# A change to a kernel

A Trainium2 kernel in Tile for eight cores. Each change is traced through the code before it is run; then its result is given, and at the end why.

## The inputs

From the reference program:

~~~python
kernel_name = 'mk_seq_postln_d1_jaxref_r8_814f01'
~~~

The reference program's inputs, by name, type and shape, before any split over the cores:

~~~text
L0_attn_x: bfloat16 [16, 512, 128]
L0_attn_Wq: bfloat16 [128, 1024]
L0_attn_Wk: bfloat16 [128, 1024]
L0_attn_Wv: bfloat16 [128, 1024]
L0_attn_Wg: bfloat16 [128, 1024]
L0_attn_Wo: bfloat16 [1024, 128]
L0_ffn_lin0_w: bfloat16 [128, 128]
L0_ffn_lin0_b: bfloat16 [128]
L0_ffn_swi1_w1: bfloat16 [128, 128]
L0_ffn_swi1_b1: bfloat16 [128]
L0_ffn_swi1_w2: bfloat16 [128, 128]
L0_ffn_swi1_b2: bfloat16 [128]
L0_ffn_gate_w: bfloat16 [8, 128]
L0_ffn_exp_w1: bfloat16 [8, 128, 128]
L0_ffn_exp_w3: bfloat16 [8, 128, 128]
L0_ffn_exp_w2: bfloat16 [8, 128, 128]
L0_ffn_sh_w1: bfloat16 [128, 256]
L0_ffn_sh_w3: bfloat16 [128, 256]
L0_ffn_sh_w2: bfloat16 [256, 128]
L0_ffn_lin1_w: bfloat16 [128, 128]
L0_ffn_lin1_b: bfloat16 [128]
L0_ffn_swi2_w1: bfloat16 [128, 128]
L0_ffn_swi2_b1: bfloat16 [128]
L0_ffn_swi2_w2: bfloat16 [128, 128]
L0_ffn_swi2_b2: bfloat16 [128]
~~~

## The kernel

This version passes the check below.

~~~python
import numpy as np
import ml_dtypes
import concourse.bass as bass
from concourse import mybir
BF = mybir.dt.bfloat16
FH = mybir.dt.float16
F32 = mybir.dt.float32
U16 = mybir.dt.uint16
ALU = mybir.AluOpType
AF = mybir.ActivationFunctionType
T = 512
D = 128
H = 8
G = 4
NC = 4
NE = 8
CORES = ("core_a", "core_b", "hbm")
LOW = (1, 2, 4, 8, 16)
def input_shard_spec():
    return {"L0_attn_x": (CORES, None, None)}
def _tables():
    p = np.arange(128)
    ident = np.eye(128, dtype=np.float32)
    place = np.zeros((128, 4, 128), np.float32)
    for j in range(4):
        place[32 * j:32 * j + 32, j, 32 * j:32 * j + 32] = np.eye(32)
    diag = np.tile(np.eye(32, dtype=np.float32), (4, 1))
    bf = np.concatenate([ident, place.reshape(128, 512), diag], axis=1).astype(ml_dtypes.bfloat16)
    masks = np.zeros((128, len(LOW), 16), np.uint16)
    s = p % 32
    for li, h in enumerate(LOW):
        for j in range(16):
            blk = j // h
            masks[:, li, j] = (s // (2 * h) == blk) & (s % (2 * h) < h)
    return bf, masks.reshape(128, -1)
def kernel(tc, ins, outs):
    nc = tc.nc
    out = outs[0]
    V, S, P, Y = nc.vector, nc.scalar, nc.gpsimd, nc.sync
    MM = nc.tensor.matmul
    tab_bf, tab_m = _tables()
    d_bf = nc.inline_tensor(tab_bf, name="tab_bf")
    d_m = nc.inline_tensor(tab_m, name="tab_m")
    from contextlib import ExitStack
    with ExitStack() as es:
        cp = es.enter_context(tc.sbuf_pool(name="const", bufs=1))
        wp = es.enter_context(tc.sbuf_pool(name="work", bufs=2))
        pp = es.enter_context(tc.psum_pool(name="ps", bufs=2))
        xt = cp.tile([128, 2, NC, D], BF, name="xt")
        xin = ins["L0_attn_x"]
        def load_x(s):
            Y.dma_start(out=xt[:, s], in_=xin[s].rearrange("(c p) d -> p c d", p=128))
        load_x(0)
        tb = cp.tile([128, 128 + 512 + 32], BF, name="tb")
        S.dma_start(out=tb[:], in_=d_bf[:, :])
        mk = cp.tile([128, len(LOW), 16], U16, name="mk")
        ident = tb[:, 0:128]
        place = tb[:, 128:640].rearrange("p (j m) -> p j m", j=4)
        dmask = tb[:, 640:672]
        def load(name, eng, shape=None, pat=None, **kw):
            ap = ins[name]
            if pat:
                src = ap.rearrange(pat, **kw)
            else:
                src = ap[tuple(slice(None) for _ in ap.shape)]
            t = cp.tile(list(src.shape), BF, name="w_" + name)
            eng.dma_start(out=t[:], in_=src)
            return t
        wk = load("L0_attn_Wk", Y)
        wq = load("L0_attn_Wq", S)
        wg = load("L0_attn_Wg", Y)
        S.dma_start(out=mk[:].rearrange("p l j -> p (l j)"), in_=d_m[:, :])
        load_x(1)
        wv = load("L0_attn_Wv", Y)
        wo = load("L0_attn_Wo", S, pat="(h v) d -> v h d", v=128)
        lin0 = load("L0_ffn_lin0_w", Y)
        s1w1 = load("L0_ffn_swi1_w1", Y)
        s1w2 = load("L0_ffn_swi1_w2", Y)
        gw = load("L0_ffn_gate_w", Y)
        ew1 = load("L0_ffn_exp_w1", Y, pat="e d h -> d e h")
        ew3 = load("L0_ffn_exp_w3", Y, pat="e d h -> d e h")
        ew2 = load("L0_ffn_exp_w2", Y, pat="e h d -> h e d")
        shw1 = load("L0_ffn_sh_w1", Y)
        shw3 = load("L0_ffn_sh_w3", Y)
        shw2 = load("L0_ffn_sh_w2", Y, pat="(a h) d -> h a d", h=128)
        lin1 = load("L0_ffn_lin1_w", Y)
        s2w1 = load("L0_ffn_swi2_w1", Y)
        s2w2 = load("L0_ffn_swi2_w2", Y)
        bcol = cp.tile([128, 4], BF, name="bcol")
        for i, n in enumerate(("lin0_b", "swi1_b1", "swi1_b2", "lin1_b")):
            Y.dma_start(out=bcol[:, i:i + 1], in_=ins["L0_ffn_" + n].rearrange("(p o) -> p o", o=1))
        brow = cp.tile([1, 2, D], BF, name="brow")
        for i, n in enumerate(("swi2_b1", "swi2_b2")):
            Y.dma_start(out=brow[:, i, :], in_=ins["L0_ffn_" + n].rearrange("(o d) -> o d", o=1))
        ones = cp.tile([128, 128], BF, name="ones")
        V.memset(ones[:], 1.0)
        mhalf = cp.tile([128, 32], F32, name="mhalf")
        V.memset(mhalf[:], -0.5)
        bcf = cp.tile([128, 4], F32, name="bcf")
        S.activation(bcf[:, 0:1], mhalf[:, 0:1], AF.Sigmoid)
        xT = cp.tile([128, 2, T], BF, name="xT")
        def transpose_x(s):
            tp = pp.tile([128, T], BF, name="tp", tag="low", bufs=2)
            for c in range(NC):
                nc.tensor.transpose(tp[:, c * 128:(c + 1) * 128], xt[:, s, c, :], ident)
            V.tensor_copy(xT[:, s, :], tp[:])
        transpose_x(0)
        wvo = cp.tile([128, H, D], BF, name="wvo")
        def make_wvo():
            wvT = cp.tile([128, H, D], BF, name="wvT")
            for hh in range(2):
                tp = pp.tile([128, T], BF, name="tp", tag="low", bufs=2)
                for j in range(4):
                    h = hh * 4 + j
                    nc.tensor.transpose(tp[:, j * 128:(j + 1) * 128], wv[:, h * 128:(h + 1) * 128], ident)
                V.tensor_copy(wvT[:, hh * 4:hh * 4 + 4, :].rearrange("p h d -> p (h d)"), tp[:])
            for hh in range(2):
                ps = pp.tile([128, 4, D], F32, name="wvops", tag="A", bufs=2)
                for j in range(4):
                    MM(ps[:, j, :], wvT[:, hh * 4 + j, :], wo[:, hh * 4 + j, :], start=True, stop=True)
                V.tensor_copy(wvo[:, hh * 4:hh * 4 + 4, :], ps[:])
        def project(s, gr, st, first):
            q = wp.tile([128, T, G], BF, name="q", bufs=4)
            k = wp.tile([128, T, G], BF, name="k", bufs=4)
            al = wp.tile([128, T, G], FH, name="al", bufs=4)
            sqk = wp.tile([128, T, G], BF, name="sqk", bufs=3)
            sqq = wp.tile([128, T, G], BF, name="sqq", bufs=3)
            st.update(q=q, k=k, al=al, sqk=sqk, sqq=sqq)
            n = 0
            todo = [(k, wk, AF.Copy), (q, wq, AF.Copy), (al, wg, AF.Sigmoid)]
            if not first:
                todo = todo[2:] + todo[:2]
            for dst, w, f in todo:
                for j in range(G):
                    tag = "A" if first and n % 2 else "proj"
                    n += 1
                    ps = pp.tile([128, T], F32, name="proj", tag=tag, bufs=2)
                    h = gr * G + j
                    MM(ps[:], w[:, h * 128:(h + 1) * 128], xT[:, s, :], start=True, stop=True)
                    if first and dst is k:
                        V.tensor_copy(dst[:, :, j], ps[:])
                    else:
                        S.activation(dst[:, :, j], ps[:], f)
                        if not first and dst is not al:
                            S.activation((sqk if dst is k else sqq)[:, :, j], ps[:], AF.Square)
                    if j % 2:
                        yield
        def norms(st, x):
            sq = st["sq" + x]
            ps = pp.tile([128, NC, G], F32, name="ssps", tag="low", bufs=2)
            for c in range(NC):
                for g in range(G):
                    MM(ps[:, c, g:g + 1], sq[:, c * 128:(c + 1) * 128, g], ones[:, 0:1], start=True, stop=True)
            ss = wp.tile([128, NC, G], F32, name="ss" + x)
            V.tensor_scalar(ss[:], ps[:], 1e-24, None, ALU.max)
            r = wp.tile([128, NC, G], F32, name="r" + x)
            P.tensor_tensor(r[:].rearrange("p c g -> p (c g)"), ss[:].rearrange("p c g -> p (c g)"), mhalf[:, 0:NC * G], ALU.pow)
            st["r" + x] = r
        def obank(name, c, tags=("o", "proj")):
            tag = tags[c % 2]
            return pp.tile([128, G, D], F32, name=name, tag=tag, bufs=1 if tag == "o" else 2)
        def values(s, gr, st):
            v = wp.tile([128, NC, G, D], BF, name="v")
            st["v"] = v
            r = st["rk"]
            for c in range(NC):
                ps = obank("vps", c, ("o", "proj") if st["first"] else ("A", "A"))
                MM(ps[:], xT[:, s, c * 128:(c + 1) * 128], wvo[:, gr * G:(gr + 1) * G, :], start=True, stop=True)
                V.tensor_tensor(v[:, c], ps[:], r[:, c, :].unsqueeze(2).to_broadcast([128, G, D]), ALU.mult)
                yield
        def attend(st):
            q, k, al = st["q"], st["k"], st["al"]
            Q = wp.tile([128, T, G], BF, name="Q")
            pw = {1: al}
            for h in (2, 4, 8, 16, 32, 64, 128):
                pw[h] = wp.tile([128, T // h, G], FH, name="P%d" % h)
            ad = wp.tile([128, G, NC, 32], BF, name="ad")
            A = wp.tile([128, G, NC, 128], BF, name="A")
            off = wp.tile([128, G, 6, 128], BF, name="off")
            st.update(A=A, off=off)
            V.tensor_tensor(Q[:], q[:], al[:], ALU.mult)
            for h in (1, 2, 4, 8, 16, 32, 64):
                Pe = pw[h][:].rearrange("p (n two) g -> p n two g", two=2)
                P.tensor_tensor(pw[2 * h][:], Pe[:, :, 0, :], Pe[:, :, 1, :], ALU.mult)
            ps = pp.tile([128, G, NC, 32], F32, name="low0", tag="low", bufs=2)
            for g in range(G):
                for c in range(NC):
                    for j in range(4):
                        t0 = c * 128 + 32 * j
                        MM(ps[32 * j:32 * j + 32, g, c, :], k[:, t0:t0 + 32, g], q[:, t0:t0 + 32, g], start=True, stop=True,
                           tile_position=(0, 32 * j))
            V.tensor_tensor(ad[:].rearrange("p g c j -> p (g c) j"), ps[:].rearrange("p g c j -> p (g c) j"),
                            dmask.unsqueeze(1).to_broadcast([128, G * NC, 32]), ALU.mult)
            yield
            def up(h):
                Pe = pw[h][:].rearrange("p (n two) g -> p n two g", two=2)
                n = T // (2 * h)
                Qv = Q[:].rearrange("p (n two h) g -> p n two h g", two=2, h=h)
                Kv = k[:].rearrange("p (n two h) g -> p n two h g", two=2, h=h)
                q0 = {64: 1, 128: 1}.get(h, 0)
                k1 = {64: 3, 128: 1}.get(h, n)
                if h == 1:
                    V.tensor_tensor(Qv[:, :, 1, 0, :], Qv[:, :, 1, 0, :], Pe[:, :, 0, :], ALU.mult)
                    V.tensor_tensor(Kv[:, :, 0, 0, :], Kv[:, :, 0, 0, :], Pe[:, :, 1, :], ALU.mult)
                else:
                    V.tensor_tensor(Qv[:, q0:, 1, :, :], Qv[:, q0:, 1, :, :],
                                    Pe[:, q0:, 0, :].unsqueeze(2).to_broadcast([128, n - q0, h, G]), ALU.mult)
                    V.tensor_tensor(Kv[:, :k1, 0, :, :], Kv[:, :k1, 0, :, :],
                                    Pe[:, :k1, 1, :].unsqueeze(2).to_broadcast([128, k1, h, G]), ALU.mult)
            if st["first"]:
                P.tensor_tensor(st["sqq"][:], q[:], q[:], ALU.mult)
            for li, h in enumerate(LOW):
                ps = pp.tile([128, G, NC, 16], F32, name="low", tag="low", bufs=2)
                for g in range(G):
                    for c in range(NC):
                        for j in range(4):
                            t0 = c * 128 + 32 * j
                            rhs = Q[:, t0:t0 + 32, g].rearrange("p (n two h) -> p n two h", two=2, h=h)[:, :, 1, :]
                            MM(ps[32 * j:32 * j + 32, g, c, :], k[:, t0:t0 + 32, g], rhs, start=True, stop=True,
                               tile_position=(0, 32 * j))
                n = 16 // h
                adv = ad[:].rearrange("p g c (n two h) -> p (g c) n two h", two=2, h=h)[:, :, :, 1, :]
                V.copy_predicated(
                    adv,
                    mk[:, li, :].rearrange("p (n h) -> p n h", h=h).unsqueeze(1).to_broadcast([128, G * NC, n, h]),
                    ps[:].rearrange("p g c (n h) -> p (g c) n h", h=h))
                up(h)
                if h == 2:
                    norms(st, "k")
                if h == 8:
                    norms(st, "q")
                yield
            dg = []
            for g in range(G):
                ps = pp.tile([128, NC, 128], F32, name="Aps", tag="A", bufs=2)
                for j in range(4):
                    MM(ps[:, :, 32 * j:32 * j + 32], place[:, j, :], ad[:, g], start=(j == 0), stop=True, skip_group_check=True)
                dg.append(ps)
                for c in range(NC):
                    for b in (0, 64):
                        t0 = c * 128 + b
                        MM(ps[b:b + 32, c, b + 32:b + 64], k[:, t0:t0 + 32, g], Q[:, t0 + 32:t0 + 64, g], start=False, stop=True,
                           tile_position=(0, b), skip_group_check=True)
                S.activation(A[:, g], ps[:], AF.Copy)
            up(32)
            yield
            for g2 in range(2):
                ps = pp.tile([128, 2, NC, 64], F32, name="A64", tag="A", bufs=2)
                for gg in range(2):
                    g = g2 * 2 + gg
                    for c in range(NC):
                        t0 = c * 128
                        MM(ps[0:64, gg, c, :], k[:, t0:t0 + 64, g], Q[:, t0 + 64:t0 + 128, g], start=True, stop=True)
                S.activation(A[0:64, 2 * g2:2 * g2 + 2, :, 64:128], ps[0:64], AF.Copy)
            up(64)
            yield
            for g2 in range(2):
                ps = pp.tile([128, 2, 2, 128], F32, name="o128", tag="A", bufs=2)
                for gg in range(2):
                    g = g2 * 2 + gg
                    for b in range(2):
                        t0 = b * 256
                        MM(ps[:, gg, b, :], k[:, t0:t0 + 128, g], Q[:, t0 + 128:t0 + 256, g], start=True, stop=True)
                S.activation(off[:, 2 * g2:2 * g2 + 2, 0:2, :], ps[:], AF.Copy)
            up(128)
            yield
            for g in range(G):
                ps = pp.tile([128, 2, 256], F32, name="o256", tag="A", bufs=2)
                for b in range(2):
                    MM(ps[:, b, :], k[:, b * 128:(b + 1) * 128, g], Q[:, 256:512, g], start=True, stop=True)
                S.activation(off[:, g, 2:6, :].rearrange("p b t -> p (b t)"), ps[:].rearrange("p b t -> p (b t)"), AF.Copy)
            yield
        OFF = {(0, 1): 0, (2, 3): 1, (0, 2): 2, (0, 3): 3, (1, 2): 4, (1, 3): 5}
        def outputs(st, res, c0, c1, tags):
            A, off, v, r = st["A"], st["off"], st["v"], st["rq"]
            for c in range(c0, c1):
                ps = obank("ops", c, tags)
                for g in range(G):
                    for i in range(c + 1):
                        lhsT = A[:, g, c, :] if i == c else off[:, g, OFF[(i, c)], :]
                        MM(ps[:, g, :], lhsT, v[:, i, g, :], start=(i == 0), stop=(i == c))
                ob = wp.tile([128, G, D], BF, name="ob", bufs=5)
                V.tensor_tensor(ob[:], ps[:], r[:, c, :].unsqueeze(2).to_broadcast([128, G, D]), ALU.mult)
                for g in range(G):
                    MM(res[:, c, :], ident, ob[:, g, :], start=False, stop=True, skip_group_check=True)
                yield
        def layernorm(src, dst, n, on_act):
            st = wp.tile([128, NC, 6], F32, name="st", bufs=3)
            mv = wp.tile([128, NC, 2], F32, name="mv", bufs=3)
            for c in range(n):
                V.bn_stats(st[:, c, :], src[:, c, :])
            for c in range(n):
                V.bn_aggr(mv[:, c, :], st[:, c, :])
            ve = wp.tile([128, NC], F32, name="ve", bufs=3)
            V.tensor_scalar(ve[:, 0:n], mv[:, 0:n, 1], 1e-5, None, ALU.add)
            rs = wp.tile([128, NC], F32, name="rs", bufs=3)
            P.tensor_tensor(rs[:, 0:n], ve[:, 0:n], mhalf[:, 0:n], ALU.pow)
            if on_act:
                nm = wp.tile([128, NC], F32, name="nm", bufs=3)
                V.scalar_tensor_tensor(nm[:, 0:n], mv[:, 0:n, 0], -1.0, rs[:, 0:n], ALU.mult, ALU.mult)
            for c in range(n):
                if on_act:
                    S.activation(dst[:, c, :], src[:, c, :], AF.Identity, bias=nm[:, c:c + 1], scale=rs[:, c:c + 1])
                else:
                    V.tensor_scalar(dst[:, c, :], src[:, c, :], mv[:, c, 0:1], rs[:, c:c + 1], ALU.subtract, ALU.mult)
        gwT = cp.tile([128, NE], BF, name="gwT")
        def ffn(x1, n, tags, pool_sc, key):
            N = n * 128
            tb2, tb1, tby = tags
            nb = dict(proj=2, low=2, A=2, o=1, res=1)
            def p2():
                if n <= 2:
                    t = pp.tile([128, 2, N], F32, name="fp2", tag=tb2, bufs=nb[tb2])
                    return t[:, 0, :], t[:, 1, :]
                return [pp.tile([128, N], F32, name="fps%d" % i, tag=tb2, bufs=nb[tb2])[:] for i in range(2)]
            def p1(dt=F32):
                return pp.tile([128, N], dt, name="fp1", tag=tb1, bufs=nb[tb1])
            def wt(name, bufs=2, dt=BF):
                return wp.tile([128, T], dt, name=name, bufs=bufs)[:, 0:N]
            tp = p1(BF)
            for c in range(n):
                nc.tensor.transpose(tp[:, c * 128:(c + 1) * 128], x1[:, c, :], ident)
            x1T = wt("x1T")
            V.tensor_copy(x1T, tp[:])
            a = p1()
            MM(a[:], lin0[:], x1T, start=True, stop=True)
            h0 = wt("h0")
            S.activation(h0, a[:], AF.Identity, bias=bcf[:, 0:1])
            a = p2()
            MM(a[0], s1w1[:], h0, start=True, stop=True)
            MM(a[1], s1w2[:], h0, start=True, stop=True)
            sl = wt("sl", 5)
            S.activation(sl, a[0], AF.Silu, bias=bcf[:, 1:2])
            h1 = wt("h1")
            V.scalar_tensor_tensor(h1, a[1], bcf[:, 2:3], sl, ALU.add, ALU.mult)
            yield
            lg = pp.tile([128, n, NE], F32, name="lg", tag=tb1, bufs=nb[tb1])
            for c in range(n):
                MM(lg[:, c, :], h1[:, c * 128:(c + 1) * 128], gwT[:], start=True, stop=True)
            rt = lambda name, w=NE, dt=F32: wp.tile([128, NC, w], dt, name=name)[:, 0:n, :]
            lgs = rt("lgs")
            V.tensor_copy(lgs, lg[:])
            m8 = rt("m8")
            for c in range(n):
                V.max(m8[:, c, :], lgs[:, c, :])
            dl = rt("dl")
            V.tensor_tensor(dl, lgs, m8[:, :, 0:1].to_broadcast([128, n, NE]), ALU.subtract)
            th = rt("th")
            S.activation(th, dl, AF.Tanh, scale=0.5)
            keep = rt("keep")
            V.tensor_tensor(keep, lgs, m8[:, :, 3:4].to_broadcast([128, n, NE]), ALU.is_ge)
            den = rt("den")
            V.tensor_scalar(den, th, -1.0, 1.0, ALU.mult, ALU.add)
            V.reciprocal(den, den)
            ex = rt("ex")
            V.scalar_tensor_tensor(ex, th, 1.0, den, ALU.add, ALU.mult)
            V.tensor_tensor(ex, ex, keep, ALU.mult)
            sm = wp.tile([128, NC], F32, name="sm")[:, 0:n]
            V.tensor_reduce(sm, ex, mybir.AxisListType.X, ALU.add)
            rc = wp.tile([128, NC], F32, name="rc")[:, 0:n]
            V.reciprocal(rc, sm)
            cw = rt("cw", NE, BF)
            V.tensor_tensor(cw, ex, rc.unsqueeze(2).to_broadcast([128, n, NE]), ALU.mult)
            yield
            y = pp.tile([128, N], F32, name="y", tag=tby, bufs=nb[tby])
            order = [NE, NE + 1] + list(range(NE))
            for k, e in enumerate(order):
                a = p2()
                if e < NE:
                    MM(a[0], ew1[:, e, :], h1, start=True, stop=True)
                    MM(a[1], ew3[:, e, :], h1, start=True, stop=True)
                    w2 = ew2[:, e, :]
                else:
                    b = e - NE
                    MM(a[0], shw1[:, b * 128:(b + 1) * 128], h1, start=True, stop=True)
                    MM(a[1], shw3[:, b * 128:(b + 1) * 128], h1, start=True, stop=True)
                    w2 = shw2[:, b, :]
                sl = wt("sl", 5)
                S.activation(sl, a[0], AF.Silu)
                if e < NE:
                    cb = p1()
                    for c in range(n):
                        MM(cb[:, c * 128:(c + 1) * 128], cw[:, c, e:e + 1].to_broadcast([128, 128]), ident, start=True, stop=True)
                    cs = wt("cs", 4)
                    S.activation(cs, cb[:], AF.Copy)
                m = wt("m", 4)
                V.tensor_tensor(m, a[1], sl, ALU.mult)
                if e < NE:
                    sc = wt("sc", 4)
                    (P if pool_sc(e) else V).tensor_tensor(sc, cs, m, ALU.mult)
                    m = sc
                MM(y[:], w2, m, start=(k == 0), stop=(k == NE + 1))
                yield
            yb = wt("yb")
            S.activation(yb, y[:], AF.Copy)
            a = p1()
            MM(a[:], lin1[:], yb, start=True, stop=True)
            h2 = wt("h2")
            S.activation(h2, a[:], AF.Identity, bias=bcf[:, 3:4])
            a = p2()
            h2v = h2.rearrange("d (p c) -> d p c", c=n)
            x1v = x1T.rearrange("d (p c) -> d p c", c=n)
            for b, w in ((0, s2w1), (1, s2w2)):
                MM(a[b], ones[0:1, :], brow[:, b, :].unsqueeze(1).to_broadcast([1, n, D]), start=True, stop=True, skip_group_check=True)
                for c in range(n):
                    MM(a[b][:, c * 128:(c + 1) * 128], h2v[:, :, c], w[:], start=False, stop=True, skip_group_check=True)
            sl = wt("sl", 5)
            S.activation(sl, a[0], AF.Silu)
            pr = wt("pr")
            V.tensor_tensor(pr, a[1], sl, ALU.mult)
            xr = pp.tile([128, n, D], F32, name="xr", tag=tby, bufs=nb[tby])
            for c in range(n):
                MM(xr[:, c, :], x1v[:, :, c], ident, start=True, stop=True, skip_group_check=True)
            MM(xr[:].rearrange("p c d -> p (c d)"), ident, pr, start=False, stop=True, skip_group_check=True)
            layernorm(xr, fin[key].rearrange("p (c d) -> p c d", d=D), n, False)
            yield
        PARTS = ((0, 0, 4), (1, 0, 2), (1, 2, 2))
        every = [cp.tile([128, 8, n * D], BF, name="every%d" % i) for i, (_, _, n) in enumerate(PARTS)]
        fin = [cp.tile([128, n * D], BF, name="fin%d" % i)[:] for i, (_, _, n) in enumerate(PARTS)]
        def late_setup():
            transpose_x(1)
            yield
            make_wvo()
            yield
            tp = pp.tile([128, T], BF, name="tp", tag="low", bufs=2)
            nc.tensor.transpose(tp[:, 0:NE], gw[:], ident[0:NE, 0:NE])
            V.tensor_copy(gwT[:], tp[:, 0:NE])
            V.tensor_copy(bcf[:], bcol[:])
            yield
        def run(*gens):
            gens = list(gens)
            while gens:
                for g in list(gens):
                    if next(g, gens) is gens:
                        gens.remove(g)
        def chain(*parts):
            for p in parts:
                yield from p()
        def prep(s, gr, st, first=False):
            yield from project(s, gr, st, first)
            if first:
                V.tensor_tensor(st["sqk"][:], st["k"][:], st["k"][:], ALU.mult)
            yield
        def attn(s, gr, st):
            yield from attend(st)
            yield from values(s, gr, st)
        def start_res(s, tag, bufs):
            res = pp.tile([128, NC, D], F32, name="res", tag=tag, bufs=bufs)
            MM(res[:].rearrange("p c d -> p (c d)"), ident, xt[:, s].rearrange("p c d -> p (c d)"), start=True, stop=True,
               skip_group_check=True)
            return res
        def outs_ln(res, sts, c0, c1, x1, tags):
            for a in zip(*[outputs(st, res, c0, c1, tags) for st in sts]):
                yield
            layernorm(res[:, c0:c1], x1[:], c1 - c0, True)
            yield
        def new_x1(n):
            return wp.tile([128, NC, D], BF, name="x1", bufs=3)[:, 0:n, :]
        def send(i):
            s, c0, n = PARTS[i]
            with tc.collective(replica_groups=[list(range(8))], shared_outs=[every[i][:]], sems=1) as cc:
                (recv,) = cc.sems
                cc.remote_dma_broadcast_einops(every[i][:], fin[i], remote_sem=recv, repeat="R p f -> S p R f")
                cc.wait_inc(recv, 16, acquire=[every[i][:]])
            ov = out.rearrange("(r two) (c0 p c) d -> two c0 p r (c d)", two=2, p=128, c=n)[s, c0 // n]
            for hh, eng in ((0, Y), (1, S)):
                eng.dma_start(out=ov[:, 4 * hh:4 * hh + 4], in_=every[i][:, 4 * hh:4 * hh + 4, :])
        sts = [dict(first=i < 2) for i in range(4)]
        def steps(gen, n):
            for _ in range(n):
                if next(gen, gen) is gen:
                    return
                yield
        HALF = 5
        at = [attn(i // 2, i % 2, sts[i]) for i in range(4)]
        run(prep(0, 0, sts[0], True))
        run(steps(at[0], HALF), prep(0, 1, sts[1], True))
        run(late_setup())
        run(at[0], steps(at[1], HALF), prep(1, 0, sts[2]))
        run(at[1], steps(at[2], HALF), prep(1, 1, sts[3]))
        res0 = start_res(0, "res", 1)
        x10 = new_x1(4)
        run(outs_ln(res0, sts[:2], 0, 4, x10, ("o", "proj")))
        run(at[2], at[3], ffn(x10, 4, ("proj", "o", "res"), lambda e: True, 0))
        res1 = start_res(1, "A", 2)
        xa, xb = new_x1(2), new_x1(2)
        run(outs_ln(res1, sts[2:], 0, 2, xa, ("low", "low")))
        run(outs_ln(res1, sts[2:], 2, 4, xb, ("low", "low")))
        send(0)
        run(ffn(xa, 2, ("low", "A", "res"), lambda e: e % 2, 1),
            ffn(xb, 2, ("proj", "o", "A"), lambda e: e % 2, 2))
        send(1)
        send(2)
~~~

## The check

Each version is built for the chip and then run in the instruction-level simulator with its race detector on. The run must end, and the outputs must be finite and agree with the reference within bounds. A version can fail by a data race, a semaphore race, a deadlock, NaN or inf, wrong values, a read of memory that it has not written, or a refusal by the build. The simulator fills memory that was never written with NaN and refuses most reads of bytes that still belong to an earlier tile. Tile gives a tile its slot at its first write; tiles of one tag take their slots in the order in which the code first writes them, while other ready work may be reordered; a deadlock over slots is found when the kernel is built.

## Change 1, to the kernel above

~~~diff
--- before.py
+++ after.py
@@ -129,7 +129,7 @@
             n = 0
             todo = [(k, wk, AF.Copy), (q, wq, AF.Copy), (al, wg, AF.Sigmoid)]
             if not first:
-                todo = todo[2:] + todo[:2]
+                todo = todo[2:] + [todo[1], todo[0]]
             for dst, w, f in todo:
                 for j in range(G):
                     tag = "A" if first and n % 2 else "proj"
@@ -145,6 +145,18 @@
                             S.activation((sqk if dst is k else sqq)[:, :, j], ps[:], AF.Square)
                     if j % 2:
                         yield
+                if dst is q and not first:
+                    norms(st, "q")
+            if not first:
+                rb = wp.tile([128, NC, G], BF, name="rb")
+                V.tensor_copy(rb[:], st["rq"][:])
+                for j in range(G):
+                    ps = pp.tile([128, T], F32, name="rqb", tag="proj", bufs=2)
+                    for c in range(NC):
+                        MM(ps[:, c * 128:(c + 1) * 128], rb[:, c, j:j + 1].to_broadcast([128, 128]), ident, start=True, stop=True)
+                    V.tensor_tensor(q[:, :, j], q[:, :, j], ps[:], ALU.mult)
+                    if j % 2:
+                        yield
         def norms(st, x):
             sq = st["sq" + x]
             ps = pp.tile([128, NC, G], F32, name="ssps", tag="low", bufs=2)
@@ -153,7 +165,7 @@
                     MM(ps[:, c, g:g + 1], sq[:, c * 128:(c + 1) * 128, g], ones[:, 0:1], start=True, stop=True)
             ss = wp.tile([128, NC, G], F32, name="ss" + x)
             V.tensor_scalar(ss[:], ps[:], 1e-24, None, ALU.max)
-            r = wp.tile([128, NC, G], F32, name="r" + x)
+            r = wp.tile([128, NC, G], F32, name="r" + x, bufs=4)
             P.tensor_tensor(r[:].rearrange("p c g -> p (c g)"), ss[:].rearrange("p c g -> p (c g)"), mhalf[:, 0:NC * G], ALU.pow)
             st["r" + x] = r
         def obank(name, c, tags=("o", "proj")):
@@ -168,6 +180,7 @@
                 MM(ps[:], xT[:, s, c * 128:(c + 1) * 128], wvo[:, gr * G:(gr + 1) * G, :], start=True, stop=True)
                 V.tensor_tensor(v[:, c], ps[:], r[:, c, :].unsqueeze(2).to_broadcast([128, G, D]), ALU.mult)
                 yield
+        OFF = {(0, 1): 0, (2, 3): 1, (0, 2): 2, (0, 3): 3, (1, 2): 4, (1, 3): 5}
         def attend(st):
             q, k, al = st["q"], st["k"], st["al"]
             Q = wp.tile([128, T, G], BF, name="Q")
@@ -227,9 +240,11 @@
                 up(h)
                 if h == 2:
                     norms(st, "k")
-                if h == 8:
+                if h == 8 and st["first"]:
                     norms(st, "q")
                 yield
+            yield from values(st["s"], st["gr"], st)
+            res = st.get("res")
             dg = []
             for g in range(G):
                 ps = pp.tile([128, NC, 128], F32, name="Aps", tag="A", bufs=2)
@@ -254,6 +269,13 @@
                 S.activation(A[0:64, 2 * g2:2 * g2 + 2, :, 64:128], ps[0:64], AF.Copy)
             up(64)
             yield
+            v = st["v"]
+            def acc(c, lhsT, i):
+                MM(res[:, c, :], lhsT, v[:, i, g, :], start=False, stop=True, skip_group_check=True)
+            if res is not None:
+                for c in range(NC):
+                    for g in range(G):
+                        acc(c, A[:, g, c, :], c)
             for g2 in range(2):
                 ps = pp.tile([128, 2, 2, 128], F32, name="o128", tag="A", bufs=2)
                 for gg in range(2):
@@ -264,13 +286,22 @@
                 S.activation(off[:, 2 * g2:2 * g2 + 2, 0:2, :], ps[:], AF.Copy)
             up(128)
             yield
+            if res is not None:
+                for c in (1, 3):
+                    for g in range(G):
+                        acc(c, off[:, g, OFF[(c - 1, c)], :], c - 1)
             for g in range(G):
                 ps = pp.tile([128, 2, 256], F32, name="o256", tag="A", bufs=2)
                 for b in range(2):
                     MM(ps[:, b, :], k[:, b * 128:(b + 1) * 128, g], Q[:, 256:512, g], start=True, stop=True)
                 S.activation(off[:, g, 2:6, :].rearrange("p b t -> p (b t)"), ps[:].rearrange("p b t -> p (b t)"), AF.Copy)
             yield
-        OFF = {(0, 1): 0, (2, 3): 1, (0, 2): 2, (0, 3): 3, (1, 2): 4, (1, 3): 5}
+            if res is not None:
+                for c in (2, 3):
+                    for g in range(G):
+                        for i in range(2):
+                            acc(c, off[:, g, OFF[(i, c)], :], i)
+                yield
         def outputs(st, res, c0, c1, tags):
             A, off, v, r = st["A"], st["off"], st["v"], st["rq"]
             for c in range(c0, c1):
@@ -308,11 +339,14 @@
             N = n * 128
             tb2, tb1, tby = tags
             nb = dict(proj=2, low=2, A=2, o=1, res=1)
+            cnt = [0]
             def p2():
-                if n <= 2:
-                    t = pp.tile([128, 2, N], F32, name="fp2", tag=tb2, bufs=nb[tb2])
-                    return t[:, 0, :], t[:, 1, :]
-                return [pp.tile([128, N], F32, name="fps%d" % i, tag=tb2, bufs=nb[tb2])[:] for i in range(2)]
+                if n > 2:
+                    return [pp.tile([128, N], F32, name="fps%d" % i, tag=tb2, bufs=nb[tb2])[:] for i in range(2)]
+                tag = tb2[cnt[0] % len(tb2)]
+                cnt[0] += 1
+                t = pp.tile([128, 2, N], F32, name="fp2", tag=tag, bufs=nb[tag])
+                return t[:, 0, :], t[:, 1, :]
             def p1(dt=F32):
                 return pp.tile([128, N], dt, name="fp1", tag=tb1, bufs=nb[tb1])
             def wt(name, bufs=2, dt=BF):
@@ -408,7 +442,7 @@
             S.activation(sl, a[0], AF.Silu)
             pr = wt("pr")
             V.tensor_tensor(pr, a[1], sl, ALU.mult)
-            xr = pp.tile([128, n, D], F32, name="xr", tag=tby, bufs=nb[tby])
+            xr = pp.tile([128, n, D], F32, name="xr", tag=tb1, bufs=nb[tb1])
             for c in range(n):
                 MM(xr[:, c, :], x1v[:, :, c], ident, start=True, stop=True, skip_group_check=True)
             MM(xr[:].rearrange("p c d -> p (c d)"), ident, pr, start=False, stop=True, skip_group_check=True)
@@ -442,8 +476,8 @@
                 V.tensor_tensor(st["sqk"][:], st["k"][:], st["k"][:], ALU.mult)
             yield
         def attn(s, gr, st):
+            st.update(s=s, gr=gr)
             yield from attend(st)
-            yield from values(s, gr, st)
         def start_res(s, tag, bufs):
             res = pp.tile([128, NC, D], F32, name="res", tag=tag, bufs=bufs)
             MM(res[:].rearrange("p c d -> p (c d)"), ident, xt[:, s].rearrange("p c d -> p (c d)"), start=True, stop=True,
@@ -481,13 +515,14 @@
         res0 = start_res(0, "res", 1)
         x10 = new_x1(4)
         run(outs_ln(res0, sts[:2], 0, 4, x10, ("o", "proj")))
+        res1 = start_res(1, "low", 2)
+        sts[2]["res"] = sts[3]["res"] = res1
         run(at[2], at[3], ffn(x10, 4, ("proj", "o", "res"), lambda e: True, 0))
-        res1 = start_res(1, "A", 2)
         xa, xb = new_x1(2), new_x1(2)
-        run(outs_ln(res1, sts[2:], 0, 2, xa, ("low", "low")))
-        run(outs_ln(res1, sts[2:], 2, 4, xb, ("low", "low")))
+        layernorm(res1[:, 0:2], xa, 2, True)
+        layernorm(res1[:, 2:4], xb, 2, True)
         send(0)
-        run(ffn(xa, 2, ("low", "A", "res"), lambda e: e % 2, 1),
-            ffn(xb, 2, ("proj", "o", "A"), lambda e: e % 2, 2))
+        run(ffn(xa, 2, (("low", "proj"), "A", "res"), lambda e: e % 2, 1),
+            ffn(xb, 2, (("proj", "low"), "A", "o"), lambda e: e % 2, 2))
         send(1)
         send(2)
~~~

### Trace

1. Hunks in order.
 - `project`: order for non-first groups becomes al, q, k; `norms(st, "q")` after q; new SBUF `rb` (bufs 2), four PSUM tiles `rqb` on tag "proj", and an in-place scale of q.
 - `norms`: tiles "rk" and "rq" go to bufs=4.
 - `OFF` moves above `attend`.
 - `attend`: `norms(st, "q")` at h == 8 only for first groups; `values` now runs after the LOW loop; `res` is read from `st`; `acc` adds into `res` at three places.
 - `ffn`: `p2` alternates over a tuple of tags when n <= 2; `xr` moves from `tby` to `tb1`.
 - `attn`: sets s and gr, and no longer calls `values`.
 - Tail: `res1` on tag "low" before the long run, `layernorm` called directly, new tag tuples.

2. Order in `project`. `todo` starts as [k, q, al], so `todo[2:] + [todo[1], todo[0]]` is [al, q, k]. For q each j writes `q[:, :, j]` and, by `AF.Square`, `sqq[:, :, j]`. Once j = 0..3 are done, `if dst is q and not first` calls `norms(st, "q")`, which reads all of `sqq`, by then fully written. `norms` is defined after `project` in `kernel`, but the generator body runs only from `run(...)`, so the name exists. `st["rq"]` is set before `rb` reads it.

3. Does the broadcast place rq on the right axis? `norms` gives `ps[p, c, g]`, the sum over d of q² for token c*128+p. The new matmul has lhsT `rb[:, c, j:j+1].to_broadcast([128, 128])`, so lhsT[k, m] = rb[k, c, j], and rhs `ident`. With out = lhsT.T @ rhs, out[m, t] = rb[t, c, j]. It lands in columns c*128..c*128+127, the same t that `q[:, :, j]` has. c = 0 fills 0:128 and c = 3 fills 384:512, so 512 fp32 fill one bank. Each of the four has start=True and no later accumulation in that bank, so cleared bits do no harm: by the Trainium skill's PSUM page `first_mm` clears bits, not data.

4. Legality: `V.tensor_tensor(q, q, ps)` has one PSUM input, and the skill's limit for VectorE is one. The output is SBUF bf16 at the same addresses as its first input, so the overlap is exact; with an input stream in PSUM no two-port mode can split it. Both matmul operands are bf16 in SBUF.

5. Is q scaled twice, or missed? For sts[2] and sts[3] the scaled q enters `Q = q*al` and `low0`. Every block of A and `off` is linear in the query column t, so A[s, t] carries rq[t] once. Those groups never call `outputs` any more, where `r[:, c, :]` was applied. For sts[0] and sts[1], `project` skips the block, h == 8 still makes rq from `sqq`, and `outputs` still applies it. Each group gets it exactly once. `rb` in bf16 costs a relative 2^-9 at most, while the earlier `ob` rounding per head is gone.

6. Does q reach `attend` before being scaled? `prep(1, 0, sts[2])` finishes in the third attention `run`; `at[2]` starts in the next. `prep(1, 1, sts[3])` finishes there, and `at[3]` starts in the one after. The scaling comes first in code order and Tile tracks the dependency.

7. Lifetimes of rq. Writes run sts[0], sts[1], then sts[2] and sts[3] from `project`, while sts[0] and sts[1] are still needed by `outputs`. Two slots would have blocked here; bufs=4 holds all four. "ss" tiles die at the pow, and `rb` has two uses for two slots. The growth is some hundreds of bytes per partition.

8. `values` moved. Yields in `attend`: one after `ad`, then five in LOW. HALF = 5 stops after h = 8, so `values` (after the sixth) runs only on resumption. at[0] resumes after `late_setup` made `wvo`; "rk" was set at h == 2. `v` has two slots: sts[0] and sts[1] take them and `outputs` reads them in `outs_ln(res0...)`, which precedes the resumption of at[2] that writes the third. No slot wait points forward. `st["s"]` and `st["gr"]` are set by `attn` before `attend` is entered.

9. Is `res` seen? `res = st.get("res")` executes after `values`. at[0] and at[1] finish before `sts[2]["res"] = sts[3]["res"] = res1`, so they get None; at[2] and at[3] get there later and see res1. In `acc`, `g` is a cell of `attend`, and each call sits inside `for g in range(G)`, so v and lhsT use the same g.

10. Block coverage. After the A64 copies: c = 0..3 with i = c. After the `o128` copies: c = 1 uses OFF (0,1) = 0, c = 3 uses (2,3) = 1. After `o256`: block b, half c-2 sits at 2 + 2b + (c-2); (0,2) = 2, (0,3) = 3, (1,2) = 4, (1,3) = 5 match. Totals for c = 0..3 are 1, 2, 3, 4 values of i, the set `outputs` sums. Every A and `off` region is written earlier in code than its read.

11. Bits in res1. `start_res` writes all 512 columns on 128 partitions with start=True, setting every bit; every `acc` has start=False. Could another tile's start=True clear them? The bits clear per bank, and a live "low" slot is a whole 2 KiB bank of its own. The additions hold.

12. Does res1 on "low" starve the tag? It holds one of two slots through the long run. Users there are `low0`, `low` and `ssps`. In LOW, `copy_predicated` reads the `low` tile before `norms(st, "k")` opens `ssps`, which is read before the yield. No "low" tile but res1 is live across a yield, and in each step at most one more is live. One free slot suffices, since scheduling takes slots from a free pool. ffn(x10) uses "proj", "o", "res", none of them "low". Tag "A" in `values` and `Aps` also has one live at a time.

13. `xr` on `tb1`. For n = 4 that is "o", one slot: the lin1 tile there is last read by `h2`, earlier in code. y on "res" ends at `yb`. For n = 2 it is "A", two slots shared by both generators, none live across a yield. `xr` keeps the same matmul flags as before.

14. `p2`. n = 4 passes the string "proj": two tiles, two slots, `nb["proj"]` valid. n = 2 passes tuples: xa takes low, proj, low..., xb proj, low, proj...; each is a [128, 2, 256] fp32 tile, one bank, read before the yield. The first "low" use follows both layernorms, res1's last readers. y: xa on "res", xb on "o", each free by then. No tile waits on a later one.

15. Tail: `layernorm(res1[:, 0:2], xa, 2, True)` indexes `src[:, c, :]` and `dst[:, c, :]`; `new_x1` already returns a view with n chunks. Three x1 slots serve x10, xa, xb. All `acc` calls come before in code, so Tile orders VectorE after the PE. `send` and its semaphore are untouched.

16. Weighing: no step leads to a failure. The riskiest access is the long accumulation into res1 in a "low" bank while attention rotates through that tag; the full-bank start in `start_res` and the read of each `low` tile before the next opens close it. What remains is the small rounding of `rb`. The forecast is a pass.

Verdict before the run: it passes the check (chance of passing: 88 in 100).

### Result

The version passed the check.

## Why change 1 passed

A near version deadlocked:

~~~text
concourse.bass_interp.DeadlockException: Deadlock detected!
Tile rq_1227 (needed by I-1228, InstTensorTensor from kernel.py::169) is waiting for a slot of tag 'rq' (without tag= or offset=, a tile's tag is its name) of pool 'work' (bufs=2); all of that tag's slots are held by rq_1206, rq_644.
Tile ops_2120 (needed by I-2121, InstMatmult from kernel.py::312) is waiting for a slot of tag 'o' of pool 'ps' (bufs=1); all of that tag's slots are held by ops_2101.
Tile vps_2583 (needed by I-2584, InstMatmult from kernel.py::180) is waiting for a slot of tag 'A' of pool 'ps' (bufs=2); all of that tag's slots are held by vps_2380, vps_2481.
[cut]
~~~

From that version to this one:

~~~diff
--- before.py
+++ after.py
@@ -166,5 +166,5 @@
             ss = wp.tile([128, NC, G], F32, name="ss" + x)
             V.tensor_scalar(ss[:], ps[:], 1e-24, None, ALU.max)
-            r = wp.tile([128, NC, G], F32, name="r" + x)
+            r = wp.tile([128, NC, G], F32, name="r" + x, bufs=4)
             P.tensor_tensor(r[:].rearrange("p c g -> p (c g)"), ss[:].rearrange("p c g -> p (c g)"), mhalf[:, 0:NC * G], ALU.pow)
             st["r" + x] = r
~~~

The easiest place to break is the life of "rq". The first groups' `r` is read only in `outputs`, inside `outs_ln(res0, ...)`. The change makes `project` call `norms(st, "q")` for the later groups before that. So three rq tiles must be live together, since a later group's own rq dies at its `rb` copy; `bufs=4` leaves one slot to spare.

The near version has two. Its message has rq_1227 waiting while rq_1206 and rq_644 hold both slots; likely these belong to sts[2], sts[1] and sts[0]. In the fifth round of `run(at[0], steps(at[1], HALF), prep(1, 0, sts[2]))`, at[1] reaches h == 8 and then `prep` reaches its new `norms`.

The cycle likely closes through tag "proj". `rqb` needs `rb`, which needs the waiting rq. By the stated rule, tiles of one tag are first written in code order, so the `ops` tile of c = 1, also on "proj", stays behind `rqb`. Then `outputs` cannot finish and release rq_644.

The "o" wait fits. For c = 2 a head group emits 12 matmuls, one `ob` tile, one multiply and 4 matmuls; with the `ops` tile that is 19 ids, the gap from ops_2101 to ops_2120. Its `ob` waits behind the `ob` of c = 1. The vps_2583 wait on "A" likely follows downstream. The build found this deadlock, so no program existed.

The trace in hindsight. The forecast was right. Step 7 decided it: "Two slots would have blocked here; bufs=4 holds all four", whose first half the near version's message confirms. It did not follow the cycle through "proj" and `ob`.

Step 6 is false in "finishes in the third attention `run`": of the runs that advance an `at` generator, `prep(1, 0, sts[2])` stands in the second. Its conclusion holds, as `at[2]` starts in the next one.

Step 5's bound of 2^-9 is too small: bf16 keeps eight significant bits, so rounding `rb` to nearest can cost nearly 2^-8. The scaled `q` is also rounded to bf16 once more, which steps 5 and 16 leave out.

The pass settles, for the simulator, the slot rotation of steps 12 to 14 and the rounding of `rb`. Step 13 closed `xr` on "the same matmul flags as before". Several start=True matmuls share that bank before one with start=False, which by the Trainium skill's PSUM page would lose earlier columns' sums; the passing kernel has this too, and the chip was not run.

To carry over. When a change produces a per-group tile earlier while its old readers stay late, count how many of that tag are live before the first release and compare with bufs. Then check whether the waiting tile's dependents sit ahead of those readers in another tag.
